# A change to a kernel

A Trainium2 kernel in raw Bass. Each change is traced through the code before it is run; then its result is given, and at the end why.

## The inputs

From the reference program:

~~~python
kernel_name = 'mk_seq_preln_d1_jaxref_r2_746ca2'
~~~

The reference program's inputs, by name, type and shape:

~~~text
L0_attn_x: float32 [8, 1024, 512]
L0_attn_w_qkv: float32 [512, 1536]
L0_attn_wo: float32 [512, 512]
L0_attn_lambda_q1: float32 [32]
L0_attn_lambda_q2: float32 [32]
L0_attn_lambda_k1: float32 [32]
L0_attn_lambda_k2: float32 [32]
L0_attn_norm_w: float32 [16, 32]
L0_ffn_fast_b: float32 [16, 16]
L0_ffn_w_fc: float32 [2048, 512]
L0_ffn_w_proj: float32 [512, 2048]
L0_ffn_u: float32 [2048, 16]
L0_ffn_v: float32 [16, 512]
L0_ffn_gate: float32 []
~~~

## The kernel

This version passes the check below. Parts that the changes do not touch are left out, as marked.

~~~python
import numpy as np
import concourse.bass as bass
from concourse import mybir
from contextlib import ExitStack
F32 = mybir.dt.float32
FR = mybir.dt.float32r
BF16 = mybir.dt.bfloat16
I32 = mybir.dt.int32
ALU = mybir.AluOpType
ACT = mybir.ActivationFunctionType
AX = mybir.AxisListType
B, S, E, H, HD = 8, 1024, 512, 16, 32
HID, RANK = 2048, 16
NP = H // 2
SCALE = float(1.0 / np.sqrt(np.float32(HD)))
LAMBDA_INIT = 0.8
RING = 2
NPB = 4
LAG = 2
SAFE = 32.0
class Queues:
    ENGINES = ("tensor", "scalar", "vector", "gpsimd", "sync")
    def __init__(self, nc, ctx):
        self.nc, self.ctx = nc, ctx
        self.items = {e: [] for e in self.ENGINES}
        self.value = {}
        self.done = {e: self.sem("s_" + e) for e in self.ENGINES[:4]}
    def sem(self, name):
        s = self.ctx.enter_context(self.nc.semaphore(name))
        self.value[name] = 0
        return (name, s)
    def op(self, engine, fn, waits=(), tok=False):
        sem = self.done[engine] if tok else None
        self.items[engine].append((fn, [w for w in waits if w is not None], sem, 1))
        if tok:
            self.value[sem[0]] += 1
            return (sem, self.value[sem[0]])
        return None
    def dma(self, engine, sem, dst, src, waits=(), **how):
        self.items[engine].append((lambda e: e.dma_start(dst, src, **how), [w for w in waits if w is not None], sem, 16))
        self.value[sem[0]] += 16
        return (sem, self.value[sem[0]])
    def expect(self, sem, n):
        self.value[sem[0]] += n
        return (sem, self.value[sem[0]])
    def fence(self, extra=()):
        toks = [self.op(e, lambda eng: eng.drain(), tok=True) for e in self.ENGINES[:4]]
        for e in self.ENGINES:
            self.op(e, None, toks + list(extra))
    def play(self, block):
        at = {"tensor": block.tensor, "scalar": block.scalar, "vector": block.vector, "gpsimd": block.gpsimd,
              "sync": block.sync}
        def body(name):
            def run(eng):
                seen = {}
                for fn, waits, sem, inc in self.items[name]:
                    for (wname, wsem), v in waits:
                        if seen.get(wname, 0) < v:
                            eng.wait_ge(wsem, v)
                            seen[wname] = v
                    if fn is None:
                        continue
                    ins = fn(eng)
                    if sem is not None:
                        ins.then_inc(sem[1], inc)
# ... lines 66 to 68 left out
def build(nc, x, wqkv, wo, lq1, lq2, lk1, lk2, norm_w, fast_b, w_fc, w_proj, u, v, gate, out):
    x2d = nc.dram_tensor("x2_scratch", [B * S, E], F32, kind="Internal").ap()
    qsc = nc.dram_tensor("q_scratch", [2, 4, 8, 3, 16, S], BF16, kind="Internal").ap()
    ksc = nc.dram_tensor("k_scratch", [2, 4, 8, 3, 16, S], BF16, kind="Internal").ap()
    with ExitStack() as top:
        Q = Queues(nc, top)
        op, dma = Q.op, Q.dma
        ps = top.enter_context(nc.psum_tensor("ps", [128, 8, 512], F32))
        def sbuf(ctx, name, shape, dt=F32):
            return ctx.enter_context(nc.sbuf_tensor(name, shape, dt))
# ... lines 79 to 84 left out
        op("scalar", lambda e: (e.preload_act_table_set("natural_log_exp_and_others"), None)[1])
        t_c0 = [op("gpsimd", lambda e: e.memset(ident[:], 0.0), tok=True),
                op("gpsimd", lambda e: e.memset(ind[:], 1.0), tok=True)]
        t_ident = op("gpsimd", lambda e: e.affine_select(out=ident[:], in_=ident[:], compare_op=ALU.not_equal, fill=1.0,
                     base=0, pattern=[[-1, 128]], channel_multiplier=1), [t_c0[0]], tok=True)
        t_i1 = op("gpsimd", lambda e: e.affine_select(out=ind[:], in_=ind[:], compare_op=ALU.is_ge, fill=0.0,
                  base=0, pattern=[[-16, 8]], channel_multiplier=1), [t_c0[1]], tok=True)
        t_ind = op("gpsimd", lambda e: e.affine_select(out=ind[:], in_=ind[:], compare_op=ALU.is_ge, fill=0.0,
                   base=15, pattern=[[16, 8]], channel_multiplier=-1), [t_i1], tok=True)
        t_eps = [op("gpsimd", lambda e: e.memset(eps5, 1e-5), tok=True),
                 op("gpsimd", lambda e: e.memset(eps6, 1e-6), tok=True)]
        s_small = Q.sem("s_small")
        t_gate = dma("sync", s_small, gatec, gate.partition_broadcast(128))
        ln_prev = []
        def layernorm(xin, xout, mv, st6, rs, ln_t, n, waits, put, wout=()):
# ... lines 100 to 103 left out
            def stats(i):
                t.append(op("vector", lambda e: e.bn_stats(st6[:, i, :], xin[:, i, :]), [*waits, *ln_prev], tok=True))
            def gather():
                for i in range(n):
                    a = op("vector", lambda e, i=i: e.bn_aggr(mv[:, i, :], st6[:, i, :]), [t[i]], tok=True)
                t[:] = [a]
            def scale():
                a = t[0]
                l1 = op("scalar", lambda e: e.activation(ln_t[:, 0:n], var, ACT.Ln, bias=eps5), [a] + t_eps, tok=True)
                l2 = op("scalar", lambda e: e.activation(rs[:, 0:n], ln_t[:, 0:n], ACT.Exp, scale=-0.5), [l1], tok=True)
                t[:] = [a, l2]
            def newton():
                a, l2 = t
                c1 = op("vector", lambda e: e.tensor_tensor(h, rs[:, 0:n], rs[:, 0:n], ALU.mult), [l2], tok=True)
                c2 = op("vector", lambda e: e.tensor_scalar(g, var, 1e-5, -0.5, ALU.add, ALU.mult), [a], tok=True)
                c3 = op("vector", lambda e: e.tensor_tensor(h, h, g, ALU.mult), [c1, c2], tok=True)
                c4 = op("vector", lambda e: e.scalar_tensor_tensor(out=rs[:, 8:8 + n], in0=h, scalar=1.5, in1=rs[:, 0:n],
                        op0=ALU.add, op1=ALU.mult), [c3], tok=True)
                t[:] = [c4]
            def apply(i):
                last = op("vector", lambda e: e.tensor_scalar(xout[:, i, :], xin[:, i, :], mv[:, i, 0:1],
                          rs[:, 8 + i:9 + i], ALU.subtract, ALU.mult), [t[0], *wout], tok=True)
                if i == n - 1:
                    ln_prev[:] = [last]
                    put(last)
            return [lambda i=i: stats(i) for i in range(n)] + [gather, scale, newton] + [lambda i=i: apply(i) for i in range(n)]
        with ExitStack() as g1:
# ... lines 131 to 149 left out
            xr = sbuf(g1, "xr", [128, E])
            sqb = sbuf(g1, "sqb", [128, 3, E], BF16)
            indb = sbuf(g1, "indb", [128, 8], BF16)
            blk = sbuf(g1, "blk", [128, 128])
# ... lines 154 to 167 left out
            with ExitStack() as al:
                hml = sbuf(al, "hml", [128, 4, 3, 512], BF16)
                r1 = sbuf(al, "r1", [128, 2, 512])
            with ExitStack() as al:
# ... lines 172 to 176 left out
            def parts(i):
                if i < 4:
                    return [(scf, 4 * i + t, slice(t * 512, t * 512 + 512)) for t in range(4)]
                return [(scp, i - 4, slice(0, 2048))]
            def load_weights(i, waits):
                dst = wf[:, i % 3, :].rearrange("p (t e) -> p t e", t=4) if i < 4 else wf[:, i % 3, :]
                wtok[i] = dma("sync", s_wf[i % 3], dst, wsrc[i], waits)
            def magnitudes(i, waits):
                for sc, col, c in parts(i):
                    abs_tok[i] = op("scalar", lambda e, sc=sc, col=col, c=c: e.activation(
                        ta[:, i % 2, c], wf[:, i % 3, c], ACT.Abs, accum_out=sc[:, 3, col:col + 1]),
                        [wtok[i], *ta_free[i % 2], *waits], tok=True)
            s_w = [Q.sem(f"s_w{k}") for k in range(4)]
            s_wo = Q.sem("s_wo")
            s_x = Q.sem("s_x")
            s_hml = [Q.sem(f"s_hml{i}") for i in range(4)]
            s_ring = [Q.sem(f"s_ring{i}") for i in range(RING)]
            s_mh = Q.sem("s_mh")
# ... lines 195 to 198 left out
            def x_chunk(b, c):
                return x[b, c * 512:(c + 1) * 512, :].rearrange("(t p) e -> p t e", p=128)
            t_x = dma("sync", s_x, xin[:], x_chunk(0, 0))
            wqk = wqkv.rearrange("(k p) n -> p k n", p=128)
            t_w = [dma("sync", s_w[k], wst[:, k, :], wqk[:, k, :]) for k in range(4)]
            for i, l in enumerate((lq1, lk1, lq2, lk2)):
                t_lam = dma("sync", s_small, lam[:, i, :], l.partition_broadcast(128))
            nwr = norm_w.rearrange("(p h) d -> h d p", h=2)
            for i in range(4):
                t_nw = dma("sync", s_small, nw[32 * i:32 * i + 32, :], nwr[i // 2], allow_slow_non_contiguous=True)
            for k in range(4):
                t_wh = op("scalar", lambda e, k=k: e.activation(wqh[:, k, :], wst[:, k, :], ACT.Copy), [t_w[k]], tok=True)
                t_wl = op("vector", lambda e, k=k: e.tensor_tensor(wql[:, k, :], wst[:, k, :], wqh[:, k, :], ALU.subtract),
                          [t_wh], tok=True)
            wos = acc[:, 0, :].rearrange("p (k n) -> p k n", k=4)
            t_w2 = dma("sync", s_wo, wos, wo.rearrange("(k p) n -> p k n", p=128))
            dt_ = small[:, 8:16]
            tl = [op("vector", lambda e, i=i: e.tensor_tensor(lam[:, 2 * i, :], lam[:, 2 * i, :], lam[:, 2 * i + 1, :],
                     ALU.mult), [t_nw], tok=True) for i in range(2)]
            tl = [op("vector", lambda e, i=i: e.tensor_reduce(dt_[:, i:i + 1], lam[:, 2 * i, :], AX.X, ALU.add),
                     [tl[i]], tok=True) for i in range(2)]
            t_le = op("scalar", lambda e: e.activation(dt_[:, 2:4], dt_[:, 0:2], ACT.Exp), tl, tok=True)
            t_ld = op("vector", lambda e: e.tensor_tensor(dt_[:, 4:5], dt_[:, 3:4], dt_[:, 2:3], ALU.subtract), [t_le], tok=True)
            t_lam = op("vector", lambda e: e.tensor_scalar(neglam, dt_[:, 4:5], -LAMBDA_INIT, None, ALU.add), [t_ld], tok=True)
            t_nw = op("vector", lambda e: e.tensor_scalar(nw[:], nw[:], 1.0 - LAMBDA_INIT, None, ALU.mult), [t_nw], tok=True)
            t_indb = op("vector", lambda e: e.tensor_copy(indb[:], ind[:]), [t_ind], tok=True)
            tc = [op("vector", lambda e: e.memset(blk[:], 0.0), tok=True),
                  op("vector", lambda e: e.memset(ones[:], 1.0), tok=True),
                  op("vector", lambda e: e.memset(mx[:], 0.0), tok=True),
                  op("vector", lambda e: e.memset(kst[96:128, :, :, :], 1.0), tok=True)]
            for i in range(4):
                t_blk = op("vector", lambda e, i=i: e.memset(blk[32 * i:32 * i + 32, 32 * i:32 * i + 32], 1.0), [tc[0]], tok=True)
            t_ones = tc[3]
            bank = {i: [] for i in range(8)}
            p_free = [[t_wl, t_wh] for _ in range(NPB)]
            d1_free = [t_wl, t_wh]
            acc_free = [[], []]
            ring_free = [[] for _ in range(RING)]
            hml_free = [[] for _ in range(4)]
            vt_free = []
            mh_free = []
            r_free = [[], []]
            xr_free = []
            sq_free = []
            ot_free = []
            ot_w = []
            r1_free = [[], []]
            ott_free = []
            sqb_free = [[], [], []]
            xin_free = []
            xt_free = []
            xt_tok = {}
            events = {}
            slot = [0]
            dense = [True]
            def at(delay, fn):
                events.setdefault(slot[0] + delay, []).append(fn)
            def tick():
                if dense[0]:
                    filler()
                for fn in events.pop(slot[0], []):
                    fn()
                slot[0] += 1
            fill = []
            urgent = []
            pairs_in, turned, normed = [0], [0], [0]
            busy = {6: False, 7: False}
            queue = {6: [], 7: []}
            def with_bank(bk, fn):
                if busy[bk]:
                    queue[bk].append(fn)
                else:
                    busy[bk] = True
                    fn(bk)
            def read(bk, toks):
                bank[bk] = toks
                busy[bk] = False
                if queue.get(bk):
                    busy[bk] = True
                    at(1, lambda fn=queue[bk].pop(0): fn(bk))
            def filler():
                if urgent:
                    urgent.pop(0)()
                elif fill:
                    fill.pop(0)()
            reg = {}
            def turn(k, bk, t_ln, early):
                for st in range(4):
                    t = op("tensor", lambda e, st=st: e.transpose(
                        ps[:, bk, st * 128:(st + 1) * 128], xin[:, st, k * 128:(k + 1) * 128], ident[:]),
                        [t_ln, t_ident, *bank[bk]], tok=(st == 3))
                def out():
                    a = op("scalar", lambda e: e.activation(xth[:, k, :], ps[:, bk, :], ACT.Copy), [t, *xt_free], tok=True)
                    d = op("vector", lambda e: e.tensor_tensor(xtl[:, k, :], ps[:, bk, :], xth[:, k, :], ALU.subtract),
                           [a, *xt_free], tok=True)
                    xt_tok[k] = d
                    xin_free[:] = [t]
                    read(bk, [a, d])
                if early:
                    at(1, out)
                else:
                    out()
            def project(dst, mcol, lhs, waits):
                n = 0
                for k in range(4):
                    for w, xx in ((wqh, xth), (wql, xth), (wqh, xtl)):
                        if lhs == "w":
                            f = lambda e, k=k, w=w, xx=xx, n=n: e.matmul(
                                dst, w[:, k, mcol:mcol + 128], xx[:, k, :], start=(n == 0), stop=(n == 11))
                        else:
                            f = lambda e, k=k, w=w, xx=xx, n=n: e.matmul(
                                dst, xx[:, k, lhs * 128:(lhs + 1) * 128], w[:, k, mcol:mcol + 512],
                                start=(n == 0), stop=(n == 11))
                        t = op("tensor", f, [*waits, xt_tok[k]], tok=(n == 11))
                        n += 1
                return t
            mcount = [0]
            vcount = [0]
            def qk_tile(b, c, m):
                i = mcount[0]
                mcount[0] += 1
                bk = i % 4
                t = project(ps[:, bk, :], m * 128, "w", [t_wl, *bank[bk]])
                hb, rb_, qb = i % 4, i % 2, i % 3
                p = ps[:, bk, :]
                h_, m_, l_ = (hml[:, hb, j, :] for j in range(3))
                a = op("scalar", lambda e: e.activation(h_, p, ACT.Copy), [t, *hml_free[hb], *d1_free], tok=True)
                d1 = op("vector", lambda e: e.tensor_tensor(r1[:, rb_, :], p, h_, ALU.subtract), [a, *d1_free, *r1_free[rb_]], tok=True)
                d2 = op("vector", lambda e: e.tensor_copy(m_, r1[:, rb_, :]), [d1], tok=True)
                d3 = op("vector", lambda e: e.tensor_tensor(l_, r1[:, rb_, :], m_, ALU.subtract), [d2], tok=True)
                bank[bk] = [a, d1]
                r1_free[rb_] = [d3]
                g = op("gpsimd", lambda e: e.tensor_tensor(sqb[:, qb, :], h_, h_, ALU.mult), [a, *sqb_free[qb]], tok=True)
                sc = (qsc if m < 4 else ksc)[b % 2, m % 4]
                order = (0, 1, 2) if m < 4 else (2, 1, 0)
                for cc, part in enumerate(order):
                    td = dma("gpsimd", s_hml[hb], sc[:, cc, :, c * 512:(c + 1) * 512], hml[:, hb, part, :], [a, d3])
                hml_free[hb] = [td, g]
                nb = 4
                def norms():
                    tn = op("tensor", lambda e: e.matmul(ps[0:8, nb, :], indb[:], sqb[:, qb, :], start=True, stop=True),
                            [g, t_indb, *bank[nb]], tok=True)
                    dn = op("vector", lambda e: e.tensor_reduce(nmx[0:8, c * 8 + m:c * 8 + m + 1], ps[0:8, nb, :], AX.X,
                            ALU.max), [tn], tok=True)
                    bank[nb] = [dn]
                    sqb_free[qb] = [tn]
                    return dn
                return norms, td
            def v_tile(c, st):
                i = mcount[0]
                mcount[0] += 1
                bk = i % 4
                t = project(ps[:, bk, :], 2 * E, st, [t_wl, *bank[bk]])
                a = op("scalar", lambda e: e.activation(vt[:, c * 4 + st, :], ps[:, bk, :], ACT.Copy),
                       [t, *vt_free], tok=True)
                bank[bk] = [a]
                return t, a
            def flag(t_n):
                a = op("vector", lambda e: e.tensor_tensor(nmx[:, 16:24], nmx[:, 0:8], nmx[:, 8:16], ALU.max), [t_n], tok=True)
                a = op("vector", lambda e: e.tensor_tensor(nmx[:, 24:28], nmx[:, 16:20], nmx[:, 20:24], ALU.mult), [a], tok=True)
                a = op("vector", lambda e: e.tensor_scalar(nmx[:, 28:32], nmx[:, 24:28], (SAFE / SCALE) ** 2, None,
                       ALU.is_gt), [a], tok=True)
                a = op("vector", lambda e: e.tensor_reduce(nmx[:, 32:33], nmx[:, 28:32], AX.X, ALU.max), [a], tok=True)
                t = op("tensor", lambda e: e.matmul(ps[0:1, 4, 0:1], nmx[0:8, 32:33], ones[0:8, 0:1], start=True, stop=True),
                       [a, t_ones, *bank[4]], tok=True)
                d = op("vector", lambda e: e.tensor_copy(fl[:], ps[0:1, 4, 0:1]), [t], tok=True)
                bank[4] = [d]
                z = op("vector", lambda e: e.memset(mh[:], 0.0), mh_free, tok=True)
                mh_free.clear()
                def load(name):
                    def fn(e):
                        reg[name] = e.value_load(fl[0:1, 0:1], min_val=0, max_val=8)
                    return fn
                op("tensor", load("tensor"), [d])
                op("vector", load("vector"), [d])
                return z
            def load_pair(b, q, t_sc):
                r = (b * NP + q) % RING
                tile, s0 = q // 2, 4 * (q % 2)
                w = [*t_sc, *ring_free[r]]
                row = 0
                for n in (3, 2, 1):
                    for dst, sc, c0 in ((qst, qsc, 0), (kst, ksc, 3 - n)):
                        t = dma("sync", s_ring[r], dst[row:row + 16 * n, r, :, :],
                                sc[b % 2, tile, s0:s0 + 4, c0:c0 + n].rearrange("s c d n -> (c d) s n"), w)
                    row += 16 * n
                return t
            def shift_pair(b, q, t_zero, t_stack, t_act):
                r = (b * NP + q) % RING
                base_pe, base_dve = Q.value["s_gpe"], Q.value["s_gdve"]
                spe, sdve = s_gpe[1], s_gdve[1]
                n_pe, n_dve = 33, 36
                prev_mh = list(mh_free)
                before = [*t_act, t_stack] + [w for bk in range(4) for w in bank[bk]]
                def pe(e):
                    with e.If(reg["tensor"] > 0):
                        for (_, ws), v_ in before:
                            e.wait_ge(ws, v_)
                        for i in range(32):
                            sl, st = i // 8, i % 8
                            if i >= 2:
                                e.wait_ge(sdve, base_dve + i - 1)
                            for c in range(2):
                                l = e.matmul(ps[:, 2 * (i % 2) + c, :], qst[0:96, r, sl, st * 128:(st + 1) * 128],
                                             kst[0:96, r, sl, c * 512:(c + 1) * 512], start=True, stop=True)
                            l.then_inc(spe, 1)
                        e.wait_ge(sdve, base_dve + 32)
                        e.transpose(ps[:, 0, 0:128], mx[:], ident[:]).then_inc(spe, 1)
                        e.wait_ge(sdve, base_dve + n_dve)
                    with e.Else():
                        e.sem_inc(spe, n_pe)
                def dve(e):
                    with e.If(reg["vector"] > 0):
                        for (_, ws), v_ in prev_mh:
                            e.wait_ge(ws, v_)
                        for i in range(32):
                            e.wait_ge(spe, base_pe + i + 1)
                            e.tensor_reduce(mx[:, i:i + 1], ps[:, 2 * (i % 2):2 * (i % 2) + 2, :], AX.XY, ALU.max)\
                                .then_inc(sdve, 1)
                        e.wait_ge(spe, base_pe + 33)
                        e.tensor_scalar(mh[:, 0, :], ps[0:32, 0, 0:128], -1.0, None, ALU.mult).then_inc(sdve, 1)
                        e.wait_ge(sdve, base_dve + 33)
                        e.scalar_tensor_tensor(out=mr[:], in0=ps[0:32, 0, 0:128], scalar=-1.0, in1=mh[:, 0, :],
                                               op0=ALU.mult, op1=ALU.subtract).then_inc(sdve, 1)
                        e.wait_ge(sdve, base_dve + 34)
                        e.tensor_copy(mh[:, 1, :], mr[:]).then_inc(sdve, 1)
                        e.wait_ge(sdve, base_dve + 35)
                        e.tensor_tensor(mh[:, 2, :], mr[:], mh[:, 1, :], ALU.subtract).then_inc(sdve, 1)
                    with e.Else():
                        e.sem_inc(sdve, n_dve)
                op("tensor", pe)
                op("vector", dve)
                Q.expect(s_gpe, n_pe)
                t_m = Q.expect(s_gdve, n_dve)
                for c in range(3):
                    t = dma("sync", s_ring[r], qst[96 + c:97 + c, r, :, :].rearrange("o s (t i) -> o (s t) i", i=128),
                            mh[:, c, :], [t_m, t_zero, *ring_free[r]])
                mh_free[:] = [t]
                return t
            def post_half(b, p, j, t_pv, t_acc):
                st = {}
                def p_l(a0):
                    st["bl"] = a0
                    def piece(n):
                        for c4 in range(4):
                            a = c4 * 512 + n * 256
                            t = op("tensor", lambda e, c4=c4, a=a: e.matmul(
                                ps[32 * c4:32 * c4 + 32, a0, n * 256:n * 256 + 256], ones[:], acc[:, j, a:a + 256],
                                start=(n == 0), stop=True, skip_group_check=True),
                                [t_acc, t_ones] + (bank[a0] if n == 0 else []), tok=(c4 == 3))
                        if n == 1:
                            st["l"] = t
                            acc_free[j] = [t]
                            at(1, p_r)
                    urgent.append(lambda: piece(0))
                    urgent.append(lambda: piece(1))
                def p_r():
                    a0 = st["bl"]
                    a = op("scalar", lambda e: e.activation(rl[:, j, :], ps[:, a0, :], ACT.Ln), [st["l"], *r_free[j]], tok=True)
                    read(a0, [a])
                    a = op("scalar", lambda e: e.activation(rl[:, j, :], rl[:, j, :], ACT.Exp, scale=-1.0), [a], tok=True)
                    st["r"] = a
                    at(1, p_t)
                def p_t():
                    if j == 0:
                        t = op("vector", lambda e: e.tensor_tensor(rl[:, 0, :], ps[:, 4, :], rl[:, 0, :], ALU.mult),
                               [t_pv, st["r"]], tok=True)
                        bank[4] = [t]
                        ot_w[:] = [t]
                        return
                    assert normed[0] == b * NP + p
                    t = op("vector", lambda e: e.scalar_tensor_tensor(out=ot[:], in0=ps[:, 5, :], scalar=neglam,
                           in1=rl[:, 1, :], op0=ALU.mult, op1=ALU.mult), [t_pv, st["r"], t_lam, *ot_free], tok=True)
                    bank[5] = [t]
                    r_free[1] = [t]
                    t = op("vector", lambda e: e.tensor_tensor(ot[:], ot[:], rl[:, 0, :], ALU.add), [t, *ot_w], tok=True)
                    r_free[0] = [t]
                    st["o"] = t
                    at(3, p_sq)
                def p_sq():
                    assert turned[0] == b * NP + p
                    st["s"] = op("scalar", lambda e: e.activation(sq[:], ot[:], ACT.Square), [st["o"], *sq_free], tok=True)
                    at(1, lambda: with_bank(7, p_rms))
                def p_rms(a0):
                    st["bm"] = a0
                    def piece(n):
                        c = slice(n * 256, n * 256 + 256)
                        t = op("tensor", lambda e: e.matmul(ps[:, a0, c], blk[:], sq[:, c], start=(n == 0), stop=True,
                               skip_group_check=True), [st["s"], t_blk] + (bank[a0] if n == 0 else []), tok=True)
                        if n == 1:
                            st["m"] = t
                            at(3, p_rr)
                    urgent.append(lambda: piece(0))
                    urgent.append(lambda: piece(1))
                def p_rr():
                    a0 = st["bm"]
                    a = op("scalar", lambda e: e.activation(sq[:], ps[:, a0, :], ACT.Ln, bias=eps6, scale=1.0 / HD),
                           [st["m"], *t_eps], tok=True)
                    read(a0, [a])
                    a = op("scalar", lambda e: e.activation(sq[:], sq[:], ACT.Exp, scale=-0.5), [a], tok=True)
                    st["rr"] = a
                    at(1, p_on)
                def p_on():
                    t = op("vector", lambda e: e.scalar_tensor_tensor(out=sq[:], in0=ot[:], scalar=nw[:, p:p + 1], in1=sq[:],
                           op0=ALU.mult, op1=ALU.mult), [st["rr"], st["o"], t_nw], tok=True)
                    ot_free[:] = [t, st["s"]]
                    normed[0] += 1
                    st["on"] = t
                    at(1, lambda: with_bank(6, lambda bk: urgent.append(lambda: p_tr(bk))))
                def p_tr(a0):
                    st["bt"] = a0
                    for k in range(4):
                        t = op("tensor", lambda e, k=k: e.transpose(ps[:, a0, k * 128:(k + 1) * 128],
                               sq[:, k * 128:(k + 1) * 128], ident[:]), [st["on"], *bank[a0]], tok=(k == 3))
                    sq_free[:] = [t]
                    turned[0] += 1
                    st["tr"] = t
                    at(1, p_hl)
                def p_hl():
                    a0 = st["bt"]
                    src = ps[:, a0, :].rearrange("p (k n) -> p k n", k=4)
                    a = op("scalar", lambda e: e.activation(oth[:], src, ACT.Copy), [st["tr"], *ott_free], tok=True)
                    d = op("vector", lambda e: e.tensor_tensor(otl[:], src, oth[:], ALU.subtract), [a, *ott_free], tok=True)
                    read(a0, [a, d])
                    st["hl"] = d
                    assert pairs_in[0] == b * NP + p
                    at(2, lambda: with_bank(6, p_wo))
                def p_wo(a0):
                    st["bw"] = a0
                    st["xr"] = dma("sync", s_xr, xr[:], x[b].rearrange("(d g) e -> g d e", g=32)[4 * p:4 * p + 4], xr_free)
                    todo = [(k, o_, w_) for k in range(4) for o_, w_ in ((oth, woh), (oth, wol), (otl, woh))]
                    def piece(m):
                        for n in range(m, m + 3):
                            k, o_, w_ = todo[n]
                            t = op("tensor", lambda e, k=k, o_=o_, w_=w_, n=n: e.matmul(
                                ps[:, a0, :], o_[:, k, :], w_[:, k, :], start=(n == 0), stop=(n == 11)),
                                [st["hl"], t_wol] + (bank[a0] if n == 0 else []), tok=(n == 11))
                        if m + 3 == 12:
                            ott_free[:] = [t]
                            pairs_in[0] += 1
                            st["wo"] = t
                            at(1, p_x2)
                    for m in range(0, 12, 3):
                        fill.append(lambda m=m: piece(m))
                def p_x2():
                    rows = x2d[b * S:(b + 1) * S, :].rearrange("(d g) e -> g d e", g=32)[4 * p:4 * p + 4]
                    a0 = st["bw"]
                    d = op("vector", lambda e: e.tensor_tensor(xr[:], ps[:, a0, :], xr[:], ALU.add),
                           [st["wo"], st["xr"]], tok=True)
                    read(a0, [d])
                    t = dma("sync", s_x2, rows, xr[:], [d])
                    xr_free[:] = [t]
                at(1, lambda: with_bank(7, p_l))
            ln_tok = {}
            def prefetch_x(b, c):
                ln_tok["x"] = dma("sync", s_x, xin[:], x_chunk(b, c), xin_free)
            def prefetch_ln(b, c):
                return layernorm(xin, xin, mv, st6, rs, ln_t, 4, [ln_tok["x"]], lambda t: ln_tok.update(ln=t))
            ln_tok["x"] = t_x
            for step in prefetch_ln(0, 0):
                step()
            for b in range(B):
                t_sc = {}
                pend = []
                t_n = None
                for c in range(2):
                    if c == 1 or b == 0:
                        for k in range(4):
                            turn(k, k, ln_tok["ln"], False)
                    if c == 0:
                        prefetch_x(b, 1)
                        if b == 0:
                            t_woh = op("scalar", lambda e: e.activation(woh[:], wos, ACT.Copy), [t_w2], tok=True)
                            t_wol = op("vector", lambda e: e.tensor_tensor(wol[:], wos, woh[:], ALU.subtract),
                                       [t_woh], tok=True)
                            acc_free[0] = [t_wol]
                    for m in (0, 4, 1, 5, 2, 6, 3, 7):
                        nrm, td = qk_tile(b, c, m)
                        t_sc.setdefault(m % 4, []).append(td)
                        if c == 1 and m == 6:
                            tl_ = {q: load_pair(b, q, t_sc[0]) for q in range(RING)}
                        pend.append(nrm)
                        if len(pend) > 2:
                            pend.pop(0)()
                        tick()
                    if c == 0:
                        steps = prefetch_ln(b, 1)
                    for st in range(4):
                        t_vp, t_va = v_tile(c, st)
                        if pend:
                            t_n = pend.pop(0)()
                        if c == 0:
                            for step in steps[:3]:
                                step()
                            steps = steps[3:]
                        if c == 1 and st == 2:
                            t_zero = flag(t_n)
                        tick()
                    xt_free[:] = [t_vp]
                d1_end = [t_vp] + [w for f in hml_free for w in f]
                for s in range(NPB):
                    p_free[s] = list(d1_end)
                dense[0] = False
                exp_tok = {}
                s_tok = [None, None]
                last_pv = [None]
                t_ring = {0: shift_pair(b, 0, t_zero, tl_[0], [])}
                if b + 1 < B:
                    prefetch_x(b + 1, 0)
                else:
                    for i in range(3):
                        load_weights(i, [t_vp])
                add_tok = [None]
                sum_tok = {}
                def pv(g, half):
                    q, j, t = g // 16, (g // 8) % 2, g % 8
                    sl = g % NPB
                    for c4 in range(4):
                        hh, ch = c4 // 2, c4 % 2
                        col, s0 = (2 * q + hh) * HD, 256 * half
                        tk = op("tensor", lambda e, c4=c4, hh=hh, ch=ch, col=col, t=t, j=j, sl=sl, s0=s0: e.matmul(
                            ps[32 * c4:32 * c4 + 32, 4 + j, s0:s0 + 256], vt[:, t, col:col + HD],
                            pr[:, sl, hh, ch * 512 + s0:ch * 512 + s0 + 256], start=(t == 0 and half == 0), stop=(t == 7),
                            skip_group_check=True),
                            [exp_tok[g], t_va] + (bank[4 + j] if t == 0 and half == 0 else []), tok=(c4 == 3))
                    if half == 0:
                        return
                    last_pv[0] = tk
                    p_free[sl].append(tk)
                    if t == 7:
                        post_half(b, q, j, tk, sum_tok[(q, j)])
                for g in range(16 * NP):
                    q, j, t = g // 16, (g // 8) % 2, g % 8
                    r = (b * NP + q) % RING
                    sl = g % NPB
                    def score(hh, r=r, j=j, t=t):
                        w = [t_ring[q], *(bank[2 * hh] + bank[2 * hh + 1])]
                        for c in range(2):
                            tk = op("tensor", lambda e, c=c: e.matmul(
                                ps[:, 2 * hh + c, :], kst[0:99, r, 2 * hh + j, t * 128:(t + 1) * 128],
                                qst[0:99, r, 2 * hh + j, c * 512:(c + 1) * 512], start=True, stop=True), w, tok=(c == 1))
                        return tk
                    def expo(hh, tk, sl=sl):
                        a = op("scalar", lambda e: e.activation(pr[:, sl, hh, :].rearrange("p (c n) -> p c n", c=2),
                               ps[:, 2 * hh:2 * hh + 2, :], ACT.Exp, scale=SCALE), [tk, *p_free[sl]], tok=True)
                        bank[2 * hh] = [a]
                        bank[2 * hh + 1] = [a]
                        return a
                    t0 = score(0)
                    if g >= LAG:
                        pv(g - LAG, 0)
                    tS = score(1)
                    if g >= LAG:
                        pv(g - LAG, 1)
                    filler()
                    expo(0, t0)
                    exp_tok[g] = expo(1, tS)
                    p_free[sl] = []
                    if t == 1:
                        d = op("vector", lambda e, j=j, s0=(g - 1) % NPB, s1=sl: e.tensor_tensor(
                            acc[:, j, :], pr[:, s0, :, :].rearrange("p a n -> p (a n)"),
                            pr[:, s1, :, :].rearrange("p a n -> p (a n)"), ALU.add), [exp_tok[g], *acc_free[j]], tok=True)
                        p_free[(g - 1) % NPB].append(d)
                        p_free[sl].append(d)
                        add_tok[0] = d
                    elif t > 1:
                        d = op("vector", lambda e, j=j, s1=sl: e.tensor_tensor(
                            acc[:, j, :], acc[:, j, :], pr[:, s1, :, :].rearrange("p a n -> p (a n)"), ALU.add),
                            [exp_tok[g], add_tok[0]], tok=True)
                        p_free[sl].append(d)
                        add_tok[0] = d
                    if t == 7:
                        sum_tok[(q, j)] = add_tok[0]
                    if g % 16 == 15:
                        ring_free[r] = [tS]
                        if q + RING < NP:
                            tl_[q + RING] = load_pair(b, q + RING, t_sc[(q + RING) // 2])
                    if g % 16 == 8 and q + 1 < NP:
                        t_ring[q + 1] = shift_pair(b, q + 1, t_zero, tl_[q + 1], [exp_tok[g]])
                    if b + 1 < B and g == 16:
                        for n, step in enumerate(prefetch_ln(b + 1, 0)):
                            at(2 * n + (2 if n > 4 else 0), step)
                    if b + 1 < B and 3 <= q < 7 and g % 16 == 10:
                        with_bank(6, lambda b6, k=q - 3: fill.append(lambda: turn(k, b6, ln_tok["ln"], True)))
                    tick()
                for i in range(LAG):
                    pv(16 * NP - LAG + i, 0)
                    pv(16 * NP - LAG + i, 1)
                dense[0] = True
                vt_free[:] = [last_pv[0]]
# ... lines 689 to 694 left out
        with ExitStack() as g2:
# ... lines 696 to 736 left out
            tr_n = [0]
            zb = [op("gpsimd", lambda e: e.memset(fba[:], 0.0), tok=True),
                  op("gpsimd", lambda e: e.memset(vrep[:], 0.0), tok=True),
                  op("gpsimd", lambda e: e.memset(on1[:], 1.0), tok=True)]
            t_u = dma("sync", s_u, us[:], u.rearrange("(t p) r -> p t r", p=128))
            x2_free, xn_free, x2tok, lntok = [[], []], [], {}, {}
            def load_rows(n):
                bf = n % 2
                x2tok[n] = dma("sync", s_x2l[bf], x2[:, bf, :, :],
                               x2d[n * 512:(n + 1) * 512, :].rearrange("(t p) e -> p t e", p=128), x2_free[bf])
            def norm_rows(n):
                return layernorm(x2[:, n % 2], xn, mv2, st62, rs2, ln2, 4, [x2tok[n]], lambda t: lntok.update({n: t}), xn_free)
# ... lines 749 to 751 left out
            for t8 in range(8):
                t_fb = dma("sync", s_fb, fba[16 * t8:16 * t8 + 16, :].rearrange("p (q c) -> p q c", q=4)[:, :, 0:16], fb4, zb)
            for q4 in range(4):
                t_fb = dma("sync", s_fb, vrep[32 * q4:32 * q4 + 16, :], v, zb)
            def ternary(i):
                fc, bf = i < 4, i % 2
                sc, c0, n = (scf, 4 * i, 4) if fc else (scp, i - 4, 1)
                cols = slice(c0, c0 + n)
                d = op("vector", lambda e: e.tensor_scalar(
                    sc[:, 0, cols], sc[:, 3, cols], 1.0 / (512 if fc else 2048), 1e-5, ALU.mult, ALU.max), [abs_tok[i]], tok=True)
                d1 = op("vector", lambda e: e.tensor_scalar(sc[:, 1, cols], sc[:, 0, cols], 0.5, None, ALU.mult), [d], tok=True)
                d2 = op("vector", lambda e: e.tensor_scalar(sc[:, 2, cols], sc[:, 0, cols], -0.5, None, ALU.mult), [d], tok=True)
                below = [op("vector", lambda e, col=col, c=c: e.tensor_scalar(
                    ta[:, bf, c], wf[:, i % 3, c], sc[:, 2, col:col + 1], None, ALU.is_lt), [d2, abs_tok[i]], tok=True)
                    for _, col, c in parts(i)]
                for (_, col, c), d3 in zip(parts(i), below):
                    d4 = op("vector", lambda e, col=col, c=c: e.scalar_tensor_tensor(
                        out=tt[:, bf, c], in0=wf[:, i % 3, c], scalar=sc[:, 1, col:col + 1], in1=ta[:, bf, c],
                        op0=ALU.is_gt, op1=ALU.subtract), [d1, d3, *tt_free[bf]], tok=True)
                ta_free[bf] = [d4]
                if i + 3 < 8:
# ... lines 773 to 795 left out
            d = op("vector", lambda e: e.reciprocal(scf[:, 1, :], scf[:, 0, :]), [d_fc], tok=True)
            d = op("vector", lambda e: e.tensor_scalar(scf[:, 2, :], scf[:, 1, :], gatec, None, ALU.mult), [d, t_gate], tok=True)
            for t in range(16):
                t_us = op("vector", lambda e, t=t: e.tensor_scalar(us[:, t, :], us[:, t, :], scf[:, 2, t:t + 1], None,
                          ALU.mult), [d, t_u], tok=True)
            for t8 in range(8):
                t_fbm = op("vector", lambda e, t8=t8: e.tensor_scalar(fbm[:, t8, :], fba[:], ind[:, t8:t8 + 1], None,
                           ALU.mult), [t_fb, t_ind], tok=True)
            for g in range(2):
                tk = op("tensor", lambda e, g=g: e.transpose(ps[:, 1, g * 128:(g + 1) * 128],
# ... lines 806 to 840 left out
            for n in range(4):
                d = op("vector", lambda e, n=n: e.tensor_scalar(dg[:, n, :], ident[:], scp[:, 0, n:n + 1], None, ALU.mult),
                       [d4], tok=True)
            tk = op("tensor", lambda e: e.matmul(ps[:, 0, :], on1[:], dg[:].rearrange("p a n -> p (a n)"), start=True,
# ... lines 845 to 860 left out
            def turn_rows(n, k):
                bf, bk = n % 2, 6 + k % 2
                for st in range(4):
                    tk = op("tensor", lambda e, st=st, k=k, bk=bk: e.transpose(
                        ps[:, bk, st * 128:(st + 1) * 128], xn[:, st, k * 128:(k + 1) * 128], ident[:]),
                        [lntok[n], *bank[bk]], tok=(st == 3))
                a = op("scalar", lambda e: e.activation(yh[:, bf, k, :], ps[:, bk, :], ACT.Copy), [tk, *y_free[bf]], tok=True)
                d = op("vector", lambda e: e.tensor_tensor(yl[:, bf, k, :], ps[:, bk, :], yh[:, bf, k, :], ALU.subtract),
                       [a, *y_free[bf]], tok=True)
                bank[bk] = [a, d]
                xn_free[:] = [tk]
                ytok[n] = d
# ... lines 873 to 888 left out
            def up(n, i):
# ... lines 890 to 903 left out
                bank[bk] = [a]
                d = op("vector", lambda e: e.tensor_tensor(sb2[:, r2, :], rb[:, r2, :], rb[:, r2, :], ALU.mult),
                       [a, *sb_free[r2]], tok=True)
                rb_free[r2] = [d]
# ... lines 908 to 915 left out
            def down(n, i, hid):
                t_h, r3 = hid
                for rt in range(4):
                    for part, h_ in enumerate((hh_, hl_)):
                        tk = op("tensor", lambda e, rt=rt, h_=h_, part=part: e.matmul(
                            ps[:, rt, :], h_[:, r3, rt * 128:(rt + 1) * 128], tP[:, i, :],
                            start=(i == 0 and part == 0), stop=(i == 15 and part == 1)),
                            [t_h] + (bank[rt] if i == 0 else []), tok=(part == 1 and (rt == 3 or i == 15)))
                    if i == 15:
                        finish(n, rt, tk)
                hid_free[r3] = [tk]
            def finish(n, rt, tk):
                bf = n % 2
                o = rt
                d = op("vector", lambda e: e.tensor_tensor(fo[:, o, :], ps[:, rt, :], prow[:], ALU.mult), [tk, *fo_free[o]], tok=True)
                bank[rt] = [d]
                def residual():
                    t = op("vector", lambda e: e.tensor_tensor(fo[:, o, :], fo[:, o, :], x2[:, bf, rt, :], ALU.add),
                           [d], tok=True)
                    rows = n * 512 + rt * 128
                    fo_free[o] = [dma("sync", s_out[o], out_rows[rows:rows + 128, :], fo[:, o, :], [t])]
                    if rt == 3:
                        x2_free[bf] = [t]
                        if n + 2 < NB2:
                            load_rows(n + 2)
# ... lines 941 to 969 left out
            for fn in later:
                fn()
            op("sync", None, [f[0] for f in fo_free])
        with nc.Block() as block:
            Q.play(block)
_INS = ['L0_attn_x', 'L0_attn_w_qkv', 'L0_attn_wo', 'L0_attn_lambda_q1', 'L0_attn_lambda_q2', 'L0_attn_lambda_k1',
        'L0_attn_lambda_k2', 'L0_attn_norm_w', 'L0_ffn_fast_b', 'L0_ffn_w_fc', 'L0_ffn_w_proj', 'L0_ffn_u', 'L0_ffn_v',
        'L0_ffn_gate']
_OUTS = [((B, S, E), 'float32')]
def kernel(**inputs):
# ... lines 980 to 985 left out
    for name in _INS:
        a = _np.ascontiguousarray(inputs[name])
        arrays[f"in_{name}_dram"] = a
        args.append(nc.dram_tensor(f"in_{name}_dram", a.shape, _mybir.dt.from_np(a.dtype), kind="ExternalInput").ap())
    for i, (shape, dtype) in enumerate(_OUTS):
        dt = _mybir.dt.from_np(_np.dtype(dtype))
        args.append(nc.dram_tensor(f"out_{i}_dram", shape, dt, kind="ExternalOutput").ap())
# ... lines 993 to 997 left out
~~~

## The check

Each version is built for the chip and then run in the instruction-level simulator with its race detector on. The run must end, and the outputs must be finite and agree with the reference within bounds. A version can fail by a data race, a semaphore race, a deadlock, NaN or inf, wrong values, a read of memory that it has not written, or a refusal by the build. The simulator fills memory that was never written with NaN and refuses most reads of bytes that still belong to an earlier tile.

## Change 1, to the kernel above

~~~diff
--- before.py
+++ after.py
@@ -326,13 +326,13 @@
                 d1 = op("vector", lambda e: e.tensor_tensor(r1[:, rb_, :], p, h_, ALU.subtract), [a, *d1_free, *r1_free[rb_]], tok=True)
                 d2 = op("vector", lambda e: e.tensor_copy(m_, r1[:, rb_, :]), [d1], tok=True)
                 d3 = op("vector", lambda e: e.tensor_tensor(l_, r1[:, rb_, :], m_, ALU.subtract), [d2], tok=True)
+                g = op("scalar", lambda e: e.activation(sqb[:, qb, :], h_, ACT.Square), [a, *sqb_free[qb]], tok=True)
                 bank[bk] = [a, d1]
                 r1_free[rb_] = [d3]
-                g = op("gpsimd", lambda e: e.tensor_tensor(sqb[:, qb, :], h_, h_, ALU.mult), [a, *sqb_free[qb]], tok=True)
                 sc = (qsc if m < 4 else ksc)[b % 2, m % 4]
                 order = (0, 1, 2) if m < 4 else (2, 1, 0)
                 for cc, part in enumerate(order):
-                    td = dma("gpsimd", s_hml[hb], sc[:, cc, :, c * 512:(c + 1) * 512], hml[:, hb, part, :], [a, d3])
+                    td = dma("sync", s_hml[hb], sc[:, cc, :, c * 512:(c + 1) * 512], hml[:, hb, part, :], [a, d3])
                 hml_free[hb] = [td, g]
                 nb = 4
                 def norms():
@@ -575,7 +575,7 @@
                     for m in (0, 4, 1, 5, 2, 6, 3, 7):
                         nrm, td = qk_tile(b, c, m)
                         t_sc.setdefault(m % 4, []).append(td)
-                        if c == 1 and m == 6:
+                        if c == 1 and m == 5:
                             tl_ = {q: load_pair(b, q, t_sc[0]) for q in range(RING)}
                         pend.append(nrm)
                         if len(pend) > 2:
~~~

### Trace

1. The diff in order.
 - Hunk 1a: `g` moves from gpsimd `tensor_tensor(h_, h_, mult)` to scalar `activation(..., ACT.Square)`. It keeps the same output `sqb[:, qb, :]`, the same input `hml[:, hb, 0, :]` and the same waits, and its token is now on `s_scalar`.
 - Hunk 1b: the three stores per tile from `hml` to `qsc`/`ksc` move from gpsimd to sync, with semaphore `s_hml[hb]` and waits `[a, d3]` unchanged.
 - Hunk 2: the first two `load_pair` calls are recorded after m=5 instead of m=6, in c=1. They touch `qst`, `kst` and `s_ring[0..1]`.

2. Operand legality of `g`. It reads bf16 in SBUF and writes bf16 in SBUF over 128 partitions and 512 elements. No PSUM is touched. Square already runs in `p_sq` beside Ln and Exp under the same preloaded set, so no new function enters. The values are fp32 squares rounded to bf16, as from the multiply. They feed only `nmx` and the threshold flag, which selects whether a shift is computed. No arithmetic fault here.

3. RAW on `h_`. `a` writes `h_` on scalar, and `g` on scalar follows with `[a, *sqb_free[qb]]`. Is same-engine order relied on? `play` emits `wait_ge` for every token not yet seen, and `a` carries `tok=True`, so the completion wait is there.

4. WAR on `sqb`, three slots. Tile 0 appends its norms; after tile 2 `len(pend)` is 3 and norms(0) is popped, setting `sqb_free[0] = [tn]`. Tile 3, qb=0, picks that token up. Tile 7, qb=1, needs norms(4), popped after tile 6. The v tiles take `mcount` 8..11 and drain the last two norms. Tile 12, qb=0, follows tile 6, whose norms were popped there. Closed by `sqb_free[qb] = [tn]`.

5. Readers of the new token. `norms` waits `[g, t_indb, *bank[4]]`, so tensor now waits on `s_scalar`. `hml_free[hb] = [td, g]`: tile i+4's `a` waits both before overwriting the slot. `d1_end` collects the same lists before `pr` may reuse the space.

6. Legality of the stores on sync. The source is [128, 512] bf16 and the destination [8, 16, 512] bf16, so there is no cast, accumulate or transpose; the Trainium skill's DMA page reserves cast and accumulate for GpSimd only. Does the 128 against 8×16 split matter? `p_x2` stores `xr[:]` [128, 512] to a [4, 32, 512] view through sync, the same form. Runs are 1024 bytes, far below the descriptor limit.

7. Counting on `s_hml`. Tile 0 brings hb 0 to 48, tile 4 to 96, tile 12 to 192 (with tile 8 a v tile, the uses are 0, 4, 12: 48, 96, 144; the figure for tile 12 is 144). Can a wait for 48 be met by tile 4's increments? Tile 4's stores wait for its `a`, which waits for `td` = 48. Three DMAs share the semaphore, yet only the full total is awaited, so partial completions cannot mislead it.

8. Deadlock on sync, which is now busier. Its entries wait on tokens: `prefetch_x` on `xin_free`, stores on `[a, d3]`, `load_pair` on `t_sc[0]` and `ring_free`, output traffic on `[d]`. Each token is made by an entry recorded before the waiter. Scalar's `g` waits on `tn` of three tiles earlier, also recorded before. The recording order is therefore a valid execution order for all queues. The If blocks of `shift_pair` come later, and its DMAs wait on `t_m` from work already recorded. No cycle forms.

9. Hunk 2 contents. The order is 0, 4, 1, 5, 2, 6, 3, 7. At c=1, m=5, `t_sc[0]` holds m=0 and m=4 of c=0 and of c=1, four tokens. `load_pair` for q=0 and q=1 has `tile` = 0 and reads only `qsc[..., 0]` and `ksc[..., 0]`. Tile 1, finished by m=5, is not read. m=2 and m=6 store to tile 2, disjoint from these loads.

10. WAR on the ring. For b=0 the rows 0..95 have no earlier reader, and the memset of `kst[96:128]` is disjoint. For b=1, `ring_free` holds the `tS` tokens of q=6 and q=7, already recorded. The wait list is identical to the old one. `s_ring` still counts six loads, then three shift DMAs.

11. WAR in DRAM: batch 2 writes `qsc[0]` again. Score matmuls of batch 0 waited `t_ring`, covering the loads; the later projection on tensor feeds `a`, which the sync store awaits. The queue change does not cut this chain.

12. Left out: the fence between phases and the update of `d1_free`. The printed tokens that could enter them keep their meaning. The riskiest new access is the sync read of the scratch by the earlier `load_pair`, closed by `w = [*t_sc, *ring_free[r]]` with all four tokens. No fault was found; the forecast is a pass.

Verdict before the run: it passes the check (chance of passing: 93 in 100).

### Result

The version passed the check.

## Why change 1 passed

A near version failed with a data race:

~~~text
PsumBankConflict: PSUM bank conflict (core 0): DVE READ(ps) and the earlier Activation READ(ps) both use PSUM bank 0, partitions 0-31, and nothing orders them: the earlier instruction is Activation instruction #14 and engine DVE is only synchronized with Activation instructions through #13.
Prior Instruction I-32705 : ACT Activation out=[dt.bfloat16@sqb_set:[[1536, 128], [1, 512]]] in=[dt.float32@ps_set:[[4096, 128], [1, 512]], 0, 1, 0] func=ActivationFunctionType.Square  update:S[s_scalar]++1
[cut]
~~~

From that version to this one:

~~~diff
--- before.py
+++ after.py
@@ -327,6 +327,6 @@
                 d2 = op("vector", lambda e: e.tensor_copy(m_, r1[:, rb_, :]), [d1], tok=True)
                 d3 = op("vector", lambda e: e.tensor_tensor(l_, r1[:, rb_, :], m_, ALU.subtract), [d2], tok=True)
-                g = op("scalar", lambda e: e.activation(sqb[:, qb, :], p, ACT.Square), [t, *sqb_free[qb]], tok=True)
-                bank[bk] = [g, d1]
+                g = op("scalar", lambda e: e.activation(sqb[:, qb, :], h_, ACT.Square), [a, *sqb_free[qb]], tok=True)
+                bank[bk] = [a, d1]
                 r1_free[rb_] = [d3]
                 sc = (qsc if m < 4 else ksc)[b % 2, m % 4]
~~~

The easiest place to break was the ordering of PSUM reads once the square moved to the Activation engine. Here `g` reads `h_`, the bf16 copy in `hml`, and waits on `a`. PSUM is read only by `a` and then by `d1`, which waits on `a`; `bank[bk] = [a, d1]` makes the next matmul into that bank wait for both.

The near version squared `p` itself, waiting on `[t, *sqb_free[qb]]`. Its `d1` still waited only on `a`, so `g` and `d1` could read one bank together. The message fits: the earlier instruction is a Square reading `ps` and writing `sqb`, Activation instruction #14, while DVE is synchronized only through #13. The DVE reader is cut from the message but is likely `d1`, with #13 as `a`. Setting `bank[bk] = [g, d1]` there protected the next writer, not the other reader.

The deciding rule comes from the message and from the Trainium skill's PSUM page: two engines must not access one bank and quadrant at once, reads against reads included. The moved stores keep `[a, d3]`, and the earlier `load_pair` already has all four `t_sc[0]` tokens.

On a chip. No chip run of this version is shown, and a pass in the simulator leaves that open.

The trace in hindsight. The forecast was right. Step 2 decided it with "No PSUM is touched", but it never tied this to the bank order between `a` and `d1`; step 12 named the scratch load as riskiest instead.

Step 7 wrote "tile 12 to 192"; the value is 144, as that step then corrected.

Step 5 said "tile i+4's `a` waits both". That fails for tiles 4 to 7: tiles 8 to 11 are v tiles, so tile 4's slot is next used by tile 12.

Step 8 said "`tn` of three tiles earlier"; tile 12 waits on tile 6's, six earlier.

Step 12 set aside the fence and the `d1_free` update, whose lines are left out; the pass settles these for the simulator.

To carry over. When a computation moves to an engine that can read PSUM, check whether its operand is the PSUM bank or an SBUF copy. If it is the bank, check its order against every other engine's reads of that bank as well as against the next write.
